# Placement of the attention denominators in PSUM in the mix phase, with the tensor-engine order and waits around them

A Trainium2 kernel in raw Bass, reviewed for correctness before it was run.

## The reference

~~~python
import numpy as np
import jax
import jax.numpy as jnp
def _softmax(x, axis=-1):
    return jax.nn.softmax(x, axis=axis)
def _gelu(x):
    return jax.nn.gelu(x, approximate=True)
def _silu(x):
    return jax.nn.silu(x)
def _sigmoid(x):
    return jax.nn.sigmoid(x)
def _layernorm(x, axis=-1, eps=1e-05):
    m = jnp.mean(x, axis=axis, keepdims=True)
    v = jnp.var(x, axis=axis, keepdims=True)
    return (x - m) / jnp.sqrt(v + eps)
def _scatter_add(tgt, idx, src, axis=0):
    return tgt.at[idx].add(src)
def _segment_sum(src, seg, n):
    return jax.ops.segment_sum(src, seg, n)
kernel_name = 'mk_gps_d1_gnn_r8_fb7c90'
def setup_inputs(seed: int=0):
    np.random.seed(seed)
    _w = jnp.asarray
    def _rec_inputs():
        import jax
        import jax.numpy as jnp
        _gk = jax.random.key(seed)
        x = -0.0003713 + 1 * jax.random.normal(jax.random.fold_in(_gk, 1), (12500, 256), jnp.float32)
        src = jax.random.randint(jax.random.fold_in(_gk, 2), (200000,), 0, 12500, jnp.int32)
        dst = jnp.minimum((12500 * jax.random.uniform(jax.random.fold_in(_gk, 3), (200000,)) ** 2.0).astype(jnp.int32), 99999)
        _o = jnp.argsort(dst, stable=True)
        src = src[_o]
        dst = dst[_o]
        edge_type_16 = jax.random.randint(jax.random.fold_in(_gk, 12), (200000,), 0, 16, jnp.int32)
        return (x, src, dst, edge_type_16)
    x, src, dst, edge_type_16 = _rec_inputs()
    def _L0_gnn_setup():
        import jax, jax.numpy as jnp
        import numpy as np
        N_NODES = 6250
        N_EDGES = 100000
        HDIM = 256
        NUMRELS = 16
        def _gru_cell(x, h, w_ih, w_hh, b_ih, b_hh):
            gi = x @ w_ih.T + b_ih
            gh = h @ w_hh.T + b_hh
            i_r, i_z, i_n = jnp.split(gi, 3, axis=-1)
            h_r, h_z, h_n = jnp.split(gh, 3, axis=-1)
            r = jax.nn.sigmoid(i_r + h_r)
            z = jax.nn.sigmoid(i_z + h_z)
            n = jnp.tanh(i_n + r * h_n)
            return (1.0 - z) * n + z * h
        key = jax.random.key(seed)
        ks = jax.random.split(key, 9)
        h = jax.random.normal(ks[0], (N_NODES, HDIM), dtype=jnp.float32)
        relvectors = jax.random.normal(ks[1], (NUMRELS, HDIM), dtype=jnp.float32)
        s = 1.0 / np.sqrt(HDIM)
        w_ih = jax.random.uniform(ks[2], (3 * HDIM, HDIM), minval=-s, maxval=s, dtype=jnp.float32)
        w_hh = jax.random.uniform(ks[3], (3 * HDIM, HDIM), minval=-s, maxval=s, dtype=jnp.float32)
        b_ih = jax.random.uniform(ks[4], (3 * HDIM,), minval=-s, maxval=s, dtype=jnp.float32)
        b_hh = jax.random.uniform(ks[5], (3 * HDIM,), minval=-s, maxval=s, dtype=jnp.float32)
        edge_src = jax.random.randint(ks[6], (N_EDGES,), 0, N_NODES, dtype=jnp.int32)
        edge_dst = jax.random.randint(ks[7], (N_EDGES,), 0, N_NODES, dtype=jnp.int32)
        edge_rel = jax.random.randint(ks[8], (N_EDGES,), 0, NUMRELS, dtype=jnp.int32)
        return {'h': h, 'relvectors': relvectors, 'w_ih': w_ih, 'w_hh': w_hh, 'b_ih': b_ih, 'b_hh': b_hh, 'edge_src': edge_src, 'edge_dst': edge_dst, 'edge_rel': edge_rel}
    _L0_gnn_all = _L0_gnn_setup()
    _L0_gnn_in = {k: v for k, v in _L0_gnn_all.items() if k in ('relvectors', 'w_ih', 'w_hh', 'b_ih', 'b_hh')}
    del _L0_gnn_all
    def _L0_mix_setup():
        import jax, jax.numpy as jnp
        import numpy as np
        D_MODEL = 256
        NHEAD = 8
        D_HEAD = D_MODEL // NHEAD
        DIM_FF = 1024
        B, L = (4, 2048)
        LN_EPS = 1e-05
        def _layernorm(x, g, b):
            mu = jnp.mean(x, axis=-1, keepdims=True)
            var = jnp.mean((x - mu) ** 2, axis=-1, keepdims=True)
            return (x - mu) * jax.lax.rsqrt(var + LN_EPS) * g + b
        def _phi(x):
            return jnp.where(x > 0, x + 1.0, jnp.exp(x))
        key = jax.random.key(seed)
        ks = jax.random.split(key, 16)
        s_in = 1.0 / np.sqrt(D_MODEL)
        s_ff = 1.0 / np.sqrt(DIM_FF)
        inp = {'x': jax.random.normal(ks[0], (B, L, D_MODEL), dtype=jnp.float32), 'Wq': jax.random.normal(ks[1], (D_MODEL, D_MODEL), dtype=jnp.float32) * s_in, 'bq': jnp.zeros((D_MODEL,), jnp.float32), 'Wk': jax.random.normal(ks[2], (D_MODEL, D_MODEL), dtype=jnp.float32) * s_in, 'bk': jnp.zeros((D_MODEL,), jnp.float32), 'Wv': jax.random.normal(ks[3], (D_MODEL, D_MODEL), dtype=jnp.float32) * s_in, 'bv': jnp.zeros((D_MODEL,), jnp.float32), 'Wo': jax.random.normal(ks[4], (D_MODEL, D_MODEL), dtype=jnp.float32) * s_in, 'bo': jnp.zeros((D_MODEL,), jnp.float32), 'W1': jax.random.normal(ks[5], (D_MODEL, DIM_FF), dtype=jnp.float32) * s_in, 'b1': jnp.zeros((DIM_FF,), jnp.float32), 'W2': jax.random.normal(ks[6], (DIM_FF, D_MODEL), dtype=jnp.float32) * s_ff, 'b2': jnp.zeros((D_MODEL,), jnp.float32), 'ln1_g': jnp.ones((D_MODEL,), jnp.float32), 'ln1_b': jnp.zeros((D_MODEL,), jnp.float32), 'ln2_g': jnp.ones((D_MODEL,), jnp.float32), 'ln2_b': jnp.zeros((D_MODEL,), jnp.float32)}
        return inp
    _L0_mix_all = _L0_mix_setup()
    _L0_mix_in = {k: v for k, v in _L0_mix_all.items() if k in ('Wq', 'bq', 'Wk', 'bk', 'Wv', 'bv', 'Wo', 'bo', 'W1', 'b1', 'W2', 'b2', 'ln1_g', 'ln1_b', 'ln2_g', 'ln2_b')}
    del _L0_mix_all
    def _L0_ffn_setup():
        import jax, jax.numpy as jnp
        import numpy as np
        BN_EPS = 0.001
        def _bn(h, g, b, m, v):
            return g * (h - m) * jax.lax.rsqrt(v + BN_EPS) + b
        key = jax.random.key(seed)
        ks = jax.random.split(key, 8)
        B, F, Df = (256, 64, 256)
        E, H, D = (8, 256, 256)
        s1 = 1.0 / np.sqrt(Df)
        s2 = 1.0 / np.sqrt(H)
        return {'x': jax.random.normal(ks[0], (B, F, Df), jnp.float32), 'Wr': jax.random.normal(ks[1], (Df, E), jnp.float32) * s1, 'br': jnp.zeros((E,), jnp.float32), 'W1': jax.random.normal(ks[2], (E, Df, H), jnp.float32) * s1, 'b1': jnp.zeros((E, H), jnp.float32), 'g1': jnp.ones((E, H), jnp.float32), 'be1': jnp.zeros((E, H), jnp.float32), 'm1': jnp.zeros((E, H), jnp.float32), 'v1': jnp.ones((E, H), jnp.float32), 'W2': jax.random.normal(ks[3], (E, H, H), jnp.float32) * s2, 'b2': jnp.zeros((E, H), jnp.float32), 'g2': jnp.ones((E, H), jnp.float32), 'be2': jnp.zeros((E, H), jnp.float32), 'm2': jnp.zeros((E, H), jnp.float32), 'v2': jnp.ones((E, H), jnp.float32), 'Wo': jax.random.normal(ks[4], (E, H, D), jnp.float32) * s2, 'bo': jnp.zeros((E, D), jnp.float32)}
    _L0_ffn_all = _L0_ffn_setup()
    _L0_ffn_in = {k: v for k, v in _L0_ffn_all.items() if k in ('Wr', 'br', 'W1', 'b1', 'g1', 'be1', 'm1', 'v1', 'W2', 'b2', 'g2', 'be2', 'm2', 'v2', 'Wo', 'bo')}
    del _L0_ffn_all
    return {'x': x, 'src': src, 'dst': dst, 'edge_type_16': edge_type_16, 'L0_gnn_relvectors': _L0_gnn_in['relvectors'], 'L0_gnn_w_ih': _L0_gnn_in['w_ih'], 'L0_gnn_w_hh': _L0_gnn_in['w_hh'], 'L0_gnn_b_ih': _L0_gnn_in['b_ih'], 'L0_gnn_b_hh': _L0_gnn_in['b_hh'], 'L0_mix_Wq': _L0_mix_in['Wq'], 'L0_mix_bq': _L0_mix_in['bq'], 'L0_mix_Wk': _L0_mix_in['Wk'], 'L0_mix_bk': _L0_mix_in['bk'], 'L0_mix_Wv': _L0_mix_in['Wv'], 'L0_mix_bv': _L0_mix_in['bv'], 'L0_mix_Wo': _L0_mix_in['Wo'], 'L0_mix_bo': _L0_mix_in['bo'], 'L0_mix_W1': _L0_mix_in['W1'], 'L0_mix_b1': _L0_mix_in['b1'], 'L0_mix_W2': _L0_mix_in['W2'], 'L0_mix_b2': _L0_mix_in['b2'], 'L0_mix_ln1_g': _L0_mix_in['ln1_g'], 'L0_mix_ln1_b': _L0_mix_in['ln1_b'], 'L0_mix_ln2_g': _L0_mix_in['ln2_g'], 'L0_mix_ln2_b': _L0_mix_in['ln2_b'], 'L0_ffn_Wr': _L0_ffn_in['Wr'], 'L0_ffn_br': _L0_ffn_in['br'], 'L0_ffn_W1': _L0_ffn_in['W1'], 'L0_ffn_b1': _L0_ffn_in['b1'], 'L0_ffn_g1': _L0_ffn_in['g1'], 'L0_ffn_be1': _L0_ffn_in['be1'], 'L0_ffn_m1': _L0_ffn_in['m1'], 'L0_ffn_v1': _L0_ffn_in['v1'], 'L0_ffn_W2': _L0_ffn_in['W2'], 'L0_ffn_b2': _L0_ffn_in['b2'], 'L0_ffn_g2': _L0_ffn_in['g2'], 'L0_ffn_be2': _L0_ffn_in['be2'], 'L0_ffn_m2': _L0_ffn_in['m2'], 'L0_ffn_v2': _L0_ffn_in['v2'], 'L0_ffn_Wo': _L0_ffn_in['Wo'], 'L0_ffn_bo': _L0_ffn_in['bo']}
def reference(x, src, dst, edge_type_16, L0_gnn_relvectors, L0_gnn_w_ih, L0_gnn_w_hh, L0_gnn_b_ih, L0_gnn_b_hh, L0_mix_Wq, L0_mix_bq, L0_mix_Wk, L0_mix_bk, L0_mix_Wv, L0_mix_bv, L0_mix_Wo, L0_mix_bo, L0_mix_W1, L0_mix_b1, L0_mix_W2, L0_mix_b2, L0_mix_ln1_g, L0_mix_ln1_b, L0_mix_ln2_g, L0_mix_ln2_b, L0_ffn_Wr, L0_ffn_br, L0_ffn_W1, L0_ffn_b1, L0_ffn_g1, L0_ffn_be1, L0_ffn_m1, L0_ffn_v1, L0_ffn_W2, L0_ffn_b2, L0_ffn_g2, L0_ffn_be2, L0_ffn_m2, L0_ffn_v2, L0_ffn_Wo, L0_ffn_bo):
    import jax
    import jax.numpy as jnp
    def _L0_gnn_ref(h, relvectors, w_ih, w_hh, b_ih, b_hh, edge_src, edge_dst, edge_rel):
        import jax, jax.numpy as jnp
        import numpy as np
        N_NODES = 6250
        N_EDGES = 100000
        HDIM = 256
        NUMRELS = 16
        def _gru_cell(x, h, w_ih, w_hh, b_ih, b_hh):
            gi = x @ w_ih.T + b_ih
            gh = h @ w_hh.T + b_hh
            i_r, i_z, i_n = jnp.split(gi, 3, axis=-1)
            h_r, h_z, h_n = jnp.split(gh, 3, axis=-1)
            r = jax.nn.sigmoid(i_r + h_r)
            z = jax.nn.sigmoid(i_z + h_z)
            n = jnp.tanh(i_n + r * h_n)
            return (1.0 - z) * n + z * h
        msg = h[edge_src] + relvectors[edge_rel]
        red = jax.ops.segment_sum(msg, edge_dst, num_segments=h.shape[0])
        return _gru_cell(red, h, w_ih, w_hh, b_ih, b_hh)
    def _L0_mix_ref(x, Wq, bq, Wk, bk, Wv, bv, Wo, bo, W1, b1, W2, b2, ln1_g, ln1_b, ln2_g, ln2_b):
        import jax, jax.numpy as jnp
        import numpy as np
        D_MODEL = 256
        NHEAD = 8
        D_HEAD = D_MODEL // NHEAD
        DIM_FF = 1024
        B, L = (4, 2048)
        LN_EPS = 1e-05
        def _layernorm(x, g, b):
            mu = jnp.mean(x, axis=-1, keepdims=True)
            var = jnp.mean((x - mu) ** 2, axis=-1, keepdims=True)
            return (x - mu) * jax.lax.rsqrt(var + LN_EPS) * g + b
        def _phi(x):
            return jnp.where(x > 0, x + 1.0, jnp.exp(x))
        Bq, Lq, _ = x.shape
        q = (x @ Wq + bq).reshape(Bq, Lq, NHEAD, D_HEAD)
        k = (x @ Wk + bk).reshape(Bq, Lq, NHEAD, D_HEAD)
        v = (x @ Wv + bv).reshape(Bq, Lq, NHEAD, D_HEAD)
        q_phi = _phi(q)
        k_phi = _phi(k)
        kv = jnp.einsum('blhd,blhe->bhde', k_phi, v)
        k_sum = k_phi.sum(axis=1)
        z = 1.0 / (jnp.einsum('blhd,bhd->blh', q_phi, k_sum) + 1e-06)
        out = jnp.einsum('blhd,bhde,blh->blhe', q_phi, kv, z)
        out = out.reshape(Bq, Lq, D_MODEL) @ Wo + bo
        x = _layernorm(x + out, ln1_g, ln1_b)
        ff = jax.nn.relu(x @ W1 + b1) @ W2 + b2
        x = _layernorm(x + ff, ln2_g, ln2_b)
        return x
    def _L0_ffn_ref(x, Wr, br, W1, b1, g1, be1, m1, v1, W2, b2, g2, be2, m2, v2, Wo, bo):
        import jax, jax.numpy as jnp
        import numpy as np
        BN_EPS = 0.001
        def _bn(h, g, b, m, v):
            return g * (h - m) * jax.lax.rsqrt(v + BN_EPS) + b
        feat = jnp.mean(x, axis=0)
        w = jax.nn.softmax(feat @ Wr + br, axis=-1)
        h = jnp.einsum('bfd,edh->bfeh', x, W1) + b1
        h = jax.nn.relu(_bn(h, g1, be1, m1, v1))
        h = jnp.einsum('bfeh,ehk->bfek', h, W2) + b2
        h = jax.nn.relu(_bn(h, g2, be2, m2, v2))
        y = jnp.einsum('bfeh,ehd->bfed', h, Wo) + bo
        return jnp.einsum('bfed,fe->bfd', y, w)
    xn = _layernorm(x, axis=-1)
    x = x + _L0_gnn_ref(xn, L0_gnn_relvectors, L0_gnn_w_ih, L0_gnn_w_hh, L0_gnn_b_ih, L0_gnn_b_hh, src, dst, edge_type_16) + _L0_mix_ref(xn[None], L0_mix_Wq, L0_mix_bq, L0_mix_Wk, L0_mix_bk, L0_mix_Wv, L0_mix_bv, L0_mix_Wo, L0_mix_bo, L0_mix_W1, L0_mix_b1, L0_mix_W2, L0_mix_b2, L0_mix_ln1_g, L0_mix_ln1_b, L0_mix_ln2_g, L0_mix_ln2_b)[0]
    x = x + _L0_ffn_ref(_layernorm(x, axis=-1)[None], L0_ffn_Wr, L0_ffn_br, L0_ffn_W1, L0_ffn_b1, L0_ffn_g1, L0_ffn_be1, L0_ffn_m1, L0_ffn_v1, L0_ffn_W2, L0_ffn_b2, L0_ffn_g2, L0_ffn_be2, L0_ffn_m2, L0_ffn_v2, L0_ffn_Wo, L0_ffn_bo)[0]
    return x
_drawn_inputs = setup_inputs
def setup_inputs(seed=0):
    import zlib
    import numpy as np
    out = dict(_drawn_inputs(seed))
    spreads = {'L0_mix_bq': (0.0, 0.8),
     'L0_mix_bk': (0.0, 0.8),
     'L0_mix_bv': (0.0, 0.1),
     'L0_mix_bo': (0.0, 0.1),
     'L0_mix_b1': (0.0, 0.336),
     'L0_mix_b2': (0.0, 0.1),
     'L0_mix_ln1_g': (1.0, 0.2),
     'L0_mix_ln1_b': (0.0, 0.1),
     'L0_mix_ln2_g': (1.0, 0.2),
     'L0_mix_ln2_b': (0.0, 0.1),
     'L0_ffn_br': (0.0, 0.551),
     'L0_ffn_b1': (0.0, 0.772),
     'L0_ffn_g1': (1.0, 0.6),
     'L0_ffn_be1': (0.0, 0.8),
     'L0_ffn_m1': (0.0, 0.78),
     'L0_ffn_v1': (1.0, 0.6),
     'L0_ffn_b2': (0.0, 0.553),
     'L0_ffn_g2': (1.0, 0.6),
     'L0_ffn_be2': (0.0, 0.582),
     'L0_ffn_m2': (0.0, 0.571),
     'L0_ffn_v2': (1.0, 0.6),
     'L0_ffn_bo': (0.0, 0.414)}
    factors = {'L0_gnn_b_ih': 8.0,
     'L0_gnn_b_hh': 8.0,
     'L0_mix_Wq': 8.0,
     'L0_mix_Wk': 8.0,
     'L0_mix_Wv': 8.0}
    for name, (base, spread) in spreads.items():
        noise = np.random.default_rng([zlib.crc32(name.encode()), seed]).standard_normal(out[name].shape)
        drawn = base * np.exp(spread * noise) if base else spread * noise
        out[name] = jnp.asarray(drawn.astype(out[name].dtype))
    for name, factor in factors.items():
        out[name] = (out[name] * factor).astype(out[name].dtype)
    return out
~~~

## The kernel before

This version failed with a data race:

~~~text
PsumBankConflict: PSUM bank conflict (core 0): PE WRITE(mix_ps_seg) and the earlier DVE READ(mix_ps_seg) both use PSUM bank 6, partitions 0-31, and nothing orders them: the earlier instruction is DVE instruction #1129 and engine PE is only synchronized with DVE instructions through #1128. Two engines may not access one 2048-byte PSUM bank within the same 32-partition quadrant at the same time, reads included and whether or not their bytes overlap (here partitions 0-127 on DVE and 0-127 on PE): the bank is one single-ported RAM per partition and the hardware does not arbitrate. On trn2 the NEFF runs to completion and NRT reports TRAINIUM_NC_ERROR_TYPE_PSUM_COLLISION (NRT_EXEC_COMPLETED_WITH_ERR, code 1004), a colliding read can return corrupted data and a colliding Activation or DVE write is mostly dropped; measured for every pairing of a PE write, an Activation read or write and a DVE read or write in one block, clean across quadrants and across banks. Order the two with a semaphore wait, or put them on different banks. (neuron-cc's scheduler fences such pairs, in a pass concourse does not run; Tile serializes the accesses to each PSUM bank.)
Prior Instruction I-9859 : DVE TensorTensor out=[dt.float32@keep_red_set:R[DVE_tmp_9872][[27200, 128], [1, 272]]] in=[dt.float32@mix_ps_seg_set:R[DVE_tmp_9866][[1024, 128], [1, 272]], dt.float32@keep_red_set:R[DVE_tmp_9872][[27200, 128], [1, 272]]] op=AluOpType.add  update:S[mix_added]++1
[cut]
~~~

Parts that the change does not touch are left out, as marked.

~~~python
from contextlib import ExitStack
import concourse.bass as bass
from concourse import mybir
ALU = mybir.AluOpType
ACT = mybir.ActivationFunctionType
AX = mybir.AxisListType
F32 = mybir.dt.float32
F32R = mybir.dt.float32r
F16 = mybir.dt.float16
I32 = mybir.dt.int32
P = 128
N, D = 12500, 256
KT = D // P
TPG = 4
G = TPG * P
GROUPS = -(-N // G)
PAIRS = GROUPS // 2
NP = GROUPS * G
TILES = NP // P
E = 200000
SC = 4
RING = 4
SA, SB = 2, 14
SUPER = GROUPS * (SA + SB)
EP = SUPER * SC * P
RELS = 16
FF = 1024
FT = FF // P
HD = 32
HPT = P // HD
NE = 8
LN_EPS = 1e-5
BN_EPS = 1e-3
DEN_EPS = 1e-6
PAIR = 2048.0
RT = N // P + 1
RW = D + RELS
MW = 2 * D + RELS
VALID = N - (GROUPS - 1) * G
NEWTON = 3
RSQRT_OPS = 1 + 3 * NEWTON
NORM_OPS = 4 + RSQRT_OPS + 1
STAT_OPS = 4 + RSQRT_OPS + 1
assert GROUPS % 2 == 1 and EP >= E and TILES <= P
assert 2 * SA % RING == 0 and 2 * SB % RING == 0 and SB == 10 + TPG
def wait(eng, sem, value):
    if not isinstance(value, int) or value > 0:
        eng.wait_ge(sem, value)
def each_group(eng, group):
    group(0, 0, 0, True)
    group(1, 1, 0, True)
    with eng.Fori(1, PAIRS) as i:
        group(i * 2, 0, i, True)
        group(i * 2 + 1, 1, i, True)
    group(GROUPS - 1, 0, PAIRS, False)
def rsqrt(dve, y, v, t, done, base):
# ... lines 57 to 100 left out
class Names:
    def __init__(self, nc, ctx, phase):
        self.nc, self.ctx, self.phase = nc, ctx, phase
    def sb(self, name, shape, dt):
        return self.ctx.enter_context(self.nc.sbuf_tensor(f"{self.phase}_{name}", shape, dt))
    def ps(self, name, shape):
        return self.ctx.enter_context(self.nc.psum_tensor(f"{self.phase}_ps_{name}", shape, F32))
    def sem(self, name):
        return self.ctx.enter_context(self.nc.semaphore(f"{self.phase}_{name}"))
def norm_phase(nc, a, d, keep):
    with ExitStack() as ctx:
# ... lines 112 to 133 left out
        with nc.Block() as block:
            @block.sync
            def _(sp):
# ... lines 137 to 139 left out
                def group(g, u, i, more):
# ... lines 141 to 146 left out
                    sp.dma_start(d["xnT"][g], xT[u][:, :, :]).then_inc(xT_out[u], 16)
                    if not (isinstance(g, int) and g == 0):
                        pairs(g - 1, 1 - u)
                    if not more:
                        pairs(g, u)
                def pairs(g, u):
# ... lines 153 to 162 left out
            def _(dve):
                dve.wait_ge(const_in, 32)
                dve.tensor_reduce(ends[:, 0, :], dst[:, :, :], AX.X, ALU.max)
                dve.tensor_reduce(ends[:, 1, :], dst[:, :, :], AX.X, ALU.min, negate=True
                                  ).then_inc(ends_done, 1)
                def group(g, u, i, more):
# ... lines 169 to 172 left out
                    norm_rows(dve, xn[u], x[u], w, normed, g * NORM_OPS)
                    if isinstance(g, int) and g == 0:
                        return
                    low_half(g - 1, 1 - u)
                    if not more:
                        low_half(g, u)
                def low_half(g, u):
# ... lines 180 to 216 left out
                each_group(pe, group)
            @block.scalar
            def _(act):
                def group(g, u, i, more):
                    act.wait_ge(normed, (g + 1) * NORM_OPS)
                    wait(act, pair_out[u], 16 * i)
                    act.activation(pair[u][:, :, 1, :], xn[u][:, :, :], ACT.Copy, scale=PAIR
                                   ).then_inc(high_done, 1)
                    act.wait_ge(turned, g + 1)
                    wait(act, xT_out[u], 16 * i)
                    for k in range(KT):
                        ins = act.activation(xT[u][:, k, :], psT[u][:, k, :], ACT.Copy)
                    ins.then_inc(xT_done, 1)
                each_group(act, group)
class Super:
    def __init__(self, start, steps, i, k, u, q):
        self.s = i * steps + (start + k)
        self.ring, self.turn = (start + k) % RING, i * (steps // RING) + (start + k) // RING
        self.i, self.u, self.q = i, u, q
def super_a(i, u, q):
    return Super(0, 2 * SA, i, SA * u + q, u, q)
def super_b(i, u, q):
    return Super(GROUPS * SA, 2 * SB, i, SB * u + q, u, q)
ATT = 1 + STAT_OPS + 2
END = 1 + STAT_OPS + 1
def mix_phase(nc, a, d, keep):
    with ExitStack() as ctx:
        m = Names(nc, ctx, "mix")
        wkv = m.sb("wkv", [P, KT, 2 * D], F32)
        wq = m.sb("wq", [P, KT, D], F32)
        wo = m.sb("wo", [P, KT, D], F32)
        w1 = m.sb("w1", [P, KT, FF], F32)
        w2 = m.sb("w2", [P, FT, D], F32)
        bkv = m.sb("bkv", [P, 2 * D], F32)
        row5 = m.sb("row5", [P, 5, D], F32)
        row_bo, row_n1b, row_b2, row_g2, row_g1 = (row5[:, c, :] for c in range(5))
        row_res = row_n1b
        col = m.sb("col", [P, 3 * KT + FT], F32)
        bq, g1, n1b, b1 = (col[:, 0:KT], col[:, KT:2 * KT], col[:, 2 * KT:3 * KT], col[:, 3 * KT:])
        kvb = m.sb("kvb", [P, KT, P], F32)
        ksb = m.sb("ksb", [P, KT, HPT], F32)
        rec = m.sb("rec", [P, TPG, KT, HPT], F32)
        edge_a = [m.sb(f"edge_a{u}", [P, SA, 3, SC], I32) for u in range(2)]
        edge_b = [m.sb(f"edge_b{u}", [P, SB, 3, SC], I32) for u in range(2)]
        msg = [m.sb(f"msg{r}", [P, SC, MW], F16) for r in range(RING)]
        hot = m.sb("hot", [P, 2, SC, P], F16)
        xT = [m.sb(f"xT{u}", [P, KT, G], F32) for u in range(2)]
        xn = m.sb("xn", [P, TPG, D], F32)
        ex = m.sb("ex", [P, G], F32)
        qphi = m.sb("qphi", [P, KT, G], F32)
        x1T = m.sb("x1T", [P, KT, G], F32)
        h = m.sb("h", [P, FT, G], F32)
        out0 = m.sb("out", [P, TPG, D], F32)
        w, w2nd = norm_work(m.sb), norm_work(m.sb, "2nd_")
        out = [out0[:, :, :], wkv[:, :, :].rearrange("p k (a d) -> p (k a) d", a=2)]
        aT = [bkv[:, :], ex[:, :]]
        attn = qphi[:, :, :].rearrange("p k (a d) -> p (k a) d", a=2)
        kb = [h[:, r, 0:D] for r in (0, 1)]
        va = [h[:, 2 + r, 0:KT * (P + 2)].rearrange("p (b c) -> p b c", b=KT) for r in (0, 1)]
        kex = [h[:, 4 + r, 0:D] for r in (0, 1)]
        kre = [h[:, 4 + r, D:2 * D] for r in (0, 1)]
        kphi = [h[:, 6 + r, 0:D] for r in (0, 1)]
        zero = qphi[:, 0, 0:P]
        pa = [m.ps(f"pa{r}", [P, G]) for r in range(2)]
        pb = m.ps("pb", [P, TPG, D])
        pc = m.ps("pc", [P, TPG, D])
        pbf = pb[:, :, :].rearrange("p (b j) d -> p b (j d)", b=2)
        pcf = pc[:, :, :].rearrange("p (b j) d -> p b (j d)", b=2)
        ring = [pbf[:, 0, :], pbf[:, 1, :], pa[0][:, :], pa[1][:, :]]
        seg = m.ps("seg", [P, 2, 2 * D])
        den = seg[:, 0, RW:RW + TPG * KT * HPT].rearrange("p (j b h) -> p j b h", j=TPG, b=KT)
        acc = pcf[:, 0, 0:KT * (P + 2)].rearrange("p (b c) -> p b c", b=KT)
        w_in = m.sem("w_in")
        edge_a_in = [m.sem(f"edge_a_in{u}") for u in range(2)]
        edge_b_in = [m.sem(f"edge_b_in{u}") for u in range(2)]
        gathered = [m.sem(f"gathered{r}") for r in range(RING)]
        gather_go = m.sem("gather_go")
        hot_ready = m.sem("hot_ready")
        summed = m.sem("summed")
        added = m.sem("added")
        super_done = m.sem("super_done")
        xT_in = [m.sem(f"xT_in{u}") for u in range(2)]
        xn_in = m.sem("xn_in")
        set_up = m.sem("set_up")
        kv_mm, kv_bias, kv_act, kphi_done, acc_mm = (
            m.sem(n) for n in ("kv_mm", "kv_bias", "kv_act", "kphi_done", "acc_mm"))
        heads_done = m.sem("heads_done")
        q_mm, q_act, qphi_done, nd_mm, rec_done, attn_done, turn_mm, aT_done, wo_mm = (
            m.sem(n) for n in ("q_mm", "q_act", "qphi_done", "nd_mm", "rec_done", "attn_done",
                               "turn_mm", "aT_done", "wo_mm"))
        att_norm, end_norm = m.sem("att_norm"), m.sem("end_norm")
        xn_bo, att, x1_mm, x1T_done, ff1_mm, h_done, ff2_mm, end, stored = (
            m.sem(n) for n in ("xn_bo", "att", "x1_mm", "x1T_done", "ff1_mm", "h_done", "ff2_mm",
                               "end", "stored"))
        N_W = 16 * 10
        with nc.Block() as block:
            @block.sync
            def _(sp):
                def edges_a(g, u):
                    sp.dma_start(edge_a[u][:, :, :, :], a["edges_a"][g]).then_inc(edge_a_in[u], 16)
                def edges_b(g, u):
                    sp.dma_start(edge_b[u][:, :, :, :], a["edges_b"][g]).then_inc(edge_b_in[u], 16)
                edges_a(0, 0)
                edges_b(0, 0)
                sp.dma_start(xT[0][:, :, :], d["xnT"][0]).then_inc(xT_in[0], 16)
                def group_a(g, u, i, more):
                    if more:
                        wait(sp, super_done, SA * g)
                        edges_a(g + 1, 1 - u)
                        wait(sp, kv_mm, TPG * g)
                        sp.dma_start(xT[1 - u][:, :, :], d["xnT"][g + 1]).then_inc(xT_in[1 - u], 16)
                    else:
                        sp.wait_ge(kv_mm, TPG * g)
                        sp.dma_start(xT[1][:, :, :], d["xnT"][0]).then_inc(xT_in[1], 16)
                        sp.dma_start(xn[:, :, :], rows(d["xn"], 0)).then_inc(xn_in, 16)
                each_group(sp, group_a)
                sp.wait_ge(q_mm, KT)
                sp.dma_start(xT[1][:, :, :], d["xnT"][1]).then_inc(xT_in[1], 16)
                def group_b(g, u, i, more):
                    if more:
                        wait(sp, super_done, 0 if isinstance(g, int) and g == 0
                             else g * SB + GROUPS * SA)
                        edges_b(g + 1, 1 - u)
                        sp.wait_ge(att, ATT * (g + 1))
                        sp.wait_ge(x1_mm, g + 1)
                        sp.dma_start(xn[:, :, :], rows(d["xn"], g + 1)).then_inc(xn_in, 16)
                    if not (isinstance(g, int) and g >= GROUPS - 2):
                        sp.wait_ge(q_mm, KT * (g + 2))
                        sp.dma_start(xT[1][:, :, :], d["xnT"][g + 2]).then_inc(xT_in[1], 16)
                    if not (isinstance(g, int) and g == 0):
                        sp.wait_ge(end, END * g)
                        sp.dma_start(rows(d["mid"], g - 1), out[1 - u]).then_inc(stored, 16)
                each_group(sp, group_b)
                sp.wait_ge(xT_in[1], 16 * (PAIRS + GROUPS + 1))
                sp.wait_ge(end, END * GROUPS)
                sp.dma_start(rows(d["mid"], GROUPS - 1), out[0]).then_inc(stored, 16)
                sp.wait_ge(stored, 16 * GROUPS)
            @block.gpsimd
            def _(pool):
                def gather(c, edge, edge_in):
                    pool.wait_ge(edge_in[c.u], 16 * (c.i + 1))
# ... lines 358 to 373 left out
            def _(pe):
                visit = pe.alloc_register("pe_visit")
                pe.reg_mov(visit, 0)
                pe.sem_inc(summed, 1)
                def segment(c):
                    count = pe.value_load(keep["reach"][0:1, bass.ds(c.s, 1), 1], min_val=1,
                                          max_val=RT)
                    with pe.Fori(0, count):
                        v = pe.snap(visit)
                        pe.wait_ge(gathered[c.ring], 16 * SC * (c.turn + 1))
                        pe.wait_ge(hot_ready, v + 1)
                        pe.wait_ge(added, v + 1)
                        to = seg[:, bass.ds(v % 2, 1), :].rearrange("p a d -> p (a d)")
                        on = hot[:, bass.ds(v % 2, 1), :, :].rearrange("p a c n -> p (a c) n")
                        for k in range(SC):
                            pe.matmul(to[:, 0:RW], on[:, k, :], msg[c.ring][:, k, D:MW],
                                      start=(k == 0), stop=False)
                            ins = pe.matmul(to[:, 0:D], on[:, k, :], msg[c.ring][:, k, 0:D],
                                            start=False, stop=(k == SC - 1))
                        ins.then_inc(summed, 1)
                        pe.reg_add(visit, visit, 1)
                    pe.drain().then_inc(super_done, 1)
                pe.wait_ge(w_in, N_W)
                pe.wait_ge(set_up, 1)
                pe.matmul(pcf[:, 0, 0:KT * (P + 2)], zero, wkv[:, 0, 0:KT * (P + 2)],
                          start=True, stop=False, skip_group_check=True)
                def group_a(g, u, i, more):
                    pe.wait_ge(xT_in[u], 16 * (i + 1))
                    def project(j):
                        wait(pe, kv_bias, TPG * g + j - 1)
                        for k in range(KT):
                            ins = pe.matmul(pa[j % 2][:, :], xT[u][:, k, j * P:(j + 1) * P],
                                            wkv[:, k, :], start=(k == 0), stop=(k == KT - 1))
                        ins.then_inc(kv_mm, 1)
                    def accumulate(j):
                        n = P if more else max(0, min(P, VALID - j * P))
                        if n == 0:
                            return
                        pe.wait_ge(kphi_done, TPG * g + j + 1)
                        last = not more and j == (VALID - 1) // P
                        for b in range(KT):
                            ins = pe.matmul(acc[:, b, 0:P + 1], kphi[j % 2][0:n, b * P:(b + 1) * P],
                                            va[j % 2][0:n, b, 0:P + 1], start=False, stop=last,
                                            skip_group_check=True)
                        ins.then_inc(acc_mm, 1)
                    project(0)
                    project(1)
                    segment(super_a(i, u, 0))
                    accumulate(0)
                    project(2)
                    accumulate(1)
                    project(3)
                    segment(super_a(i, u, 1))
                    accumulate(2)
                    accumulate(3)
                each_group(pe, group_a)
                def query(g, b):
                    if b == 0:
                        pe.wait_ge(xT_in[1], 16 * (PAIRS + 1 + g))
                        wait(pe, q_act, KT * g)
                        wait(pe, h_done, FT * (g - 1))
                    for k in range(KT):
                        ins = pe.matmul(pa[b][:, :], wq[:, k, b * P:(b + 1) * P], xT[1][:, k, :],
                                        start=(k == 0), stop=(k == KT - 1))
                    ins.then_inc(q_mm, 1)
                def attend(g):
                    pe.wait_ge(qphi_done, KT * (g + 1))
                    wait(pe, end, END * (g - 2) + 1)
                    for j in range(TPG):
                        for b in range(KT):
                            q = qphi[:, b, j * P:(j + 1) * P]
                            pe.matmul(pc[:, j, b * P:(b + 1) * P], q, kvb[:, b, :], start=True,
                                      stop=True, skip_group_check=True)
                            ins = pe.matmul(den[:, j, b, :], q, ksb[:, b, :], start=True, stop=True,
                                            skip_group_check=True)
                    ins.then_inc(nd_mm, 1)
                def turn_attention(g):
                    pe.wait_ge(attn_done, g + 1)
                    for k in range(KT):
                        for j in range(TPG):
                            ins = pe.transpose(pcf[:, k, j * P:(j + 1) * P],
                                               attn[:, j, k * P:(k + 1) * P], keep["ident"][:, :])
                    ins.then_inc(turn_mm, 1)
                def project_out(g):
                    pe.wait_ge(aT_done, KT * (g + 1))
                    if not (isinstance(g, int) and g == 0):
                        pe.wait_ge(h_done, FT * (g - 1) + FT - 2)
                    for j in range(TPG):
                        for k in range(KT):
                            ins = pe.matmul(pb[:, j, :], aT[k][:, j * P:(j + 1) * P], wo[:, k, :],
                                            start=(k == 0), stop=(k == KT - 1))
                    ins.then_inc(wo_mm, 1)
                def turn(g):
                    pe.wait_ge(att_norm, g + 1)
                    for k in range(KT):
                        for j in range(TPG):
                            ins = pe.transpose(pbf[:, k, j * P:(j + 1) * P], xn[:, j, k * P:(k + 1) * P],
                                               keep["ident"][:, :])
                    ins.then_inc(x1_mm, 1)
                def feed(g, f, more):
                    if f == 0:
                        pe.wait_ge(x1T_done, KT * (g + 1))
                    if f == 2:
                        if more:
                            pe.wait_ge(q_act, KT * (g + 2))
                        else:
                            pe.wait_ge(h_done, FT * g)
                    if f >= 4:
                        pe.wait_ge(h_done, FT * g + f - 3)
                    for k in range(KT):
                        ins = pe.matmul(ring[f % 4], w1[:, k, f * P:(f + 1) * P], x1T[:, k, :],
                                        start=(k == 0), stop=(k == KT - 1))
                    ins.then_inc(ff1_mm, 1)
                def feed_back(g, j, more):
                    if j == 0:
                        pe.wait_ge(h_done, FT * (g + 1))
                        if more:
                            pe.wait_ge(aT_done, KT * (g + 2))
                        wait(pe, end, END * (g - 1) + 1)
                    for k in range(FT):
                        ins = pe.matmul(pc[:, j, :], h[:, k, j * P:(j + 1) * P], w2[:, k, :],
                                        start=(k == 0), stop=(k == FT - 1))
                    if j == TPG - 1:
                        ins.then_inc(ff2_mm, 1)
                pe.wait_ge(heads_done, 1)
                query(0, 0)
                query(0, 1)
                attend(0)
                turn_attention(0)
                project_out(0)
                def group_b(g, u, i, more):
                    turn(g)
                    segment(super_b(i, u, 0))
                    if more:
                        query(g + 1, 0)
                    segment(super_b(i, u, 1))
                    if more:
                        query(g + 1, 1)
                    segment(super_b(i, u, 2))
                    feed(g, 0, more)
                    feed(g, 1, more)
                    segment(super_b(i, u, 3))
                    feed(g, 2, more)
                    feed(g, 3, more)
                    segment(super_b(i, u, 4))
                    if more:
                        attend(g + 1)
                    segment(super_b(i, u, 5))
                    feed(g, 4, more)
                    feed(g, 5, more)
                    segment(super_b(i, u, 6))
                    if more:
                        turn_attention(g + 1)
                    feed(g, 6, more)
                    segment(super_b(i, u, 7))
                    feed(g, 7, more)
                    segment(super_b(i, u, 8))
                    if more:
                        project_out(g + 1)
                    segment(super_b(i, u, 9))
                    for j in range(TPG):
                        feed_back(g, j, more)
                        segment(super_b(i, u, 10 + j))
                each_group(pe, group_b)
            @block.scalar
            def _(act):
                feats = "(k p) n -> p k n"
                for t, src in ((wkv[:, :, :], a["w_kv"].rearrange(feats, p=P)),
                               (bkv[:, :], a["b_kv"].partition_broadcast(P)),
                               (keep["iota"][:, :], a["iota"].partition_broadcast(P)),
                               (keep["base"][:, :], a["tile_base"].partition_broadcast(P)),
                               (wq[:, :, :], a["w_q"].rearrange(feats, p=P)),
                               (wo[:, :, :], a["w_o"].rearrange(feats, p=P)),
                               (w1[:, :, :], a["w_ff1"].rearrange(feats, p=P)),
                               (w2[:, :, :], a["w_ff2"].rearrange(feats, p=P)),
                               (row5[:, :, :], a["mix_rows"].partition_broadcast(P)),
                               (col[:, :], a["mix_cols"])):
                    act.dma_start(t, src).then_inc(w_in, 16)
# ... lines 552 to 560 left out
                def query_act(g):
                    wait(act, wo_mm, g)
                    for b in range(KT):
                        act.wait_ge(q_mm, KT * g + b + 1)
                        wait(act, qphi_done, KT * g + b)
                        act.activation(ex[:, :], pa[b][:, :], ACT.Exp, bias=bq[:, b:b + 1])
                        act.activation(qphi[:, b, :], pa[b][:, :], ACT.Relu, bias=bq[:, b:b + 1]
                                       ).then_inc(q_act, 1)
                def turn_out(g):
# ... lines 570 to 582 left out
                def group_b(g, u, i, more):
                    act.wait_ge(x1_mm, g + 1)
                    wait(act, ff1_mm, FT * g)
                    for k in range(KT):
                        act.activation(x1T[:, k, :], pbf[:, k, :], ACT.Identity, scale=g1[:, k:k + 1],
# ... lines 588 to 590 left out
                    wait(act, ff2_mm, g)
                    for f in range(FT):
                        if f == 6:
                            if more:
                                turn_out(g + 1)
                        act.wait_ge(ff1_mm, FT * g + f + 1)
                        act.activation(h[:, f, :], ring[f % 4], ACT.Relu, bias=b1[:, f:f + 1]
                                       ).then_inc(h_done, 1)
                        if f == 5 and not (isinstance(g, int) and g == 0):
                            apply_norm(out[1 - u], w2nd, end, END * (g - 1) + 1 + STAT_OPS, end_norm)
                    if more:
# ... lines 602 to 605 left out
            def _(dve):
# ... lines 607 to 613 left out
                dve.memset(zero, 0.0)
                dve.memset(kvb[:, :, :], 0.0)
                dve.memset(ksb[:, :, :], 0.0)
                dve.memset(seg[:, 1, 0:RW], 0.0)
                for r in range(2):
                    ins = dve.memset(va[r][:, :, P:P + 2], 1.0)
# ... lines 620 to 623 left out
                def add_last(v):
# ... lines 625 to 627 left out
                    red = keep["red"][:, bass.ds(t, 1), :].rearrange("p a d -> p (a d)")
                    was = seg[:, bass.ds((v + 1) % 2, 1), 0:RW].rearrange("p a d -> p (a d)")
                    dve.tensor_tensor(red, was, red, ALU.add).then_inc(added, 1)
                def load_reach(s):
                    dve.load([tile, count], keep["reach"][0:1, bass.ds(s, 1), :]
                             .rearrange("p a d -> p (a d)"))
                def segment(c, edge, edge_in, last_one=False):
# ... lines 635 to 641 left out
                    with dve.Fori(0, visits):
# ... lines 643 to 652 left out
                        dve.reg_add(tile, tile, 1)
                    if not last_one:
                        load_reach(c.s + 1)
                def group_a(g, u, i, more):
                    def bias(j):
                        dve.wait_ge(kv_mm, TPG * g + j + 1)
                        wait(dve, kv_act, TPG * g + j - 1)
                        wait(dve, acc_mm, TPG * g + j - 1)
                        dve.tensor_tensor(kb[j % 2], pa[j % 2][:, 0:D], bkv[:, 0:D], ALU.add)
                        dve.tensor_tensor(va[j % 2][:, :, 0:P],
                                          pa[j % 2][:, D:2 * D].rearrange("p (b c) -> p b c", b=KT),
                                          bkv[:, D:2 * D].rearrange("p (b c) -> p b c", b=KT),
                                          ALU.add).then_inc(kv_bias, 1)
                    def phi(j):
                        dve.wait_ge(kv_act, TPG * g + j + 1)
                        dve.scalar_tensor_tensor(kphi[j % 2], kex[j % 2], 1.0, kre[j % 2],
                                                 ALU.min, ALU.add).then_inc(kphi_done, 1)
                    if isinstance(g, int) and g == 0:
                        load_reach(0)
                    segment(super_a(i, u, 0), edge_a, edge_a_in)
# ... lines 673 to 683 left out
                for b in range(KT):
                    for r in range(0, P, HD):
                        dve.tensor_copy(kvb[r:r + HD, b, r:r + HD], acc[r:r + HD, b, r:r + HD])
                        ins = dve.tensor_copy(ksb[r:r + HD, b, r // HD:r // HD + 1],
                                              acc[r:r + HD, b, P:P + 1])
                ins.then_inc(heads_done, 1)
                def query_phi(g, b):
                    dve.wait_ge(q_act, KT * g + b + 1)
                    dve.scalar_tensor_tensor(qphi[:, b, :], ex[:, :], 1.0, qphi[:, b, :],
                                             ALU.min, ALU.add).then_inc(qphi_done, 1)
                def attention(g):
                    dve.wait_ge(nd_mm, g + 1)
                    dve.tensor_scalar(rec[:, :, :, :], den, DEN_EPS, None, ALU.add).then_inc(rec_done, 1)
                    dve.wait_ge(rec_done, 2 * g + 1)
                    dve.reciprocal(rec[:, :, :, :], rec[:, :, :, :]).then_inc(rec_done, 1)
                    dve.wait_ge(rec_done, 2 * g + 2)
                    dve.tensor_tensor(attn.rearrange("p j (h c) -> p (j h) c", c=HD),
                                      pc[:, :, :].rearrange("p j (h c) -> p (j h) c", c=HD),
                                      rec[:, :, :, :].rearrange("p j b h -> p (j b h)").unsqueeze(2)
                                      .broadcast_to([P, TPG * KT * HPT, HD]), ALU.mult
                                      ).then_inc(attn_done, 1)
                def residual(g):
# ... lines 706 to 708 left out
                def result_in(g, u):
                    dve.wait_ge(ff2_mm, g + 1)
                    dve.wait_ge(att, ATT * (g + 1))
                    dve.tensor_tensor(out[u], pc[:, :, :], out[u], ALU.add).then_inc(end, 1)
                def result_norm(g, u):
                    dve.wait_ge(end, END * g + 1)
# ... lines 715 to 730 left out
                def group_b(g, u, i, more):
                    zeroth = isinstance(g, int) and g == 0
                    def edges(q):
                        segment(super_b(i, u, q), edge_b, edge_b_in, not more and q == SB - 1)
                    edges(0)
                    if not zeroth:
                        result_in(g - 1, 1 - u)
                    dve.wait_ge(att_norm, g + 1)
# ... lines 739 to 752 left out
                    edges(4)
                    if not zeroth:
                        result_norm(g - 1, 1 - u)
                    edges(5)
                    if more:
                        attention(g + 1)
                    for q in (6, 7, 8):
                        edges(q)
                    if not zeroth:
                        result_gain(g - 1, 1 - u)
                    edges(9)
# ... lines 764 to 773 left out
def gru_phase(nc, a, d, keep):
    with ExitStack() as ctx:
# ... lines 776 to 811 left out
        with nc.Block() as block:
# ... lines 813 to 839 left out
            def _(pe):
                pe.wait_ge(c_in, 64)
                pe.wait_ge(w_split, 2)
                def messages(g):
# ... lines 844 to 851 left out
                    for b in range(KT):
                        pe.matmul(p_red[:, b, :], rel[:, b * P:(b + 1) * P], relT[:, :],
                                  start=True, stop=False)
                        for j in range(TPG):
                            ins = pe.matmul(p_red[:, b, j * P:(j + 1) * P],
# ... lines 857 to 859 left out
                def group(g, u, i, more):
                    if isinstance(g, int) and g == 0:
                        messages(0)
                    pe.wait_ge(x_low, KT * (g + 1))
# ... lines 864 to 894 left out
            def _(act):
# ... lines 896 to 899 left out
                def take(g, u, i):
                    wait(act, red_mm, g)
                    act.activation(red[:, :, :], keep["red"][:, bass.ds(g * TPG, TPG), 0:D], ACT.Copy,
                                   scale=1.0 / PAIR)
                    act.activation(relc[:, :, :], keep["red"][:, bass.ds(g * TPG, TPG), D:RW],
                                   ACT.Copy).then_inc(copied, 1)
                    act.wait_ge(relT_mm, g + 1)
# ... lines 907 to 914 left out
                def group(g, u, i, more):
                    if isinstance(g, int) and g == 0:
                        take(0, 0, 0)
                    halves(g, u, i)
# ... lines 919 to 983 left out
def experts_phase(nc, a, d, keep):
    with ExitStack() as ctx:
        m = Names(nc, ctx, "moe")
        LAYERS = 3
# ... lines 988 to 1027 left out
        SOFTMAX = 5
        ACC = 1 + NE
        n_w = LAYERS * NE
        with nc.Block() as block:
# ... lines 1032 to 1055 left out
            def _(pe):
                def passes(out, wt, act, first, last):
                    for n, (p, q) in enumerate(((wt[0], act[0]), (wt[0], act[1]), (wt[1], act[0]))):
                        ins = pe.matmul(out, p, q, start=(first and n == 0), stop=(last and n == 2))
                    return ins
                def turn(g, u):
# ... lines 1062 to 1082 left out
                def biases(g):
                    pe.wait_ge(gateT_done, g + 1)
                    wait(pe, acc_done, ACC * g)
                    for j in range(TPG):
                        ins = pe.matmul(p_y[:, j, :], gateT[:, j * P:(j + 1) * P], bo[:, :],
                                        start=True, stop=True)
                    ins.then_inc(bias_mm, 1)
                def layer1(g, u, e):
# ... lines 1091 to 1128 left out
                def group(g, u, i, more):
                    for e in range(NE):
# ... lines 1131 to 1140 left out
                        layer3(g, e)
                        if more and e == 2:
                            turn(g + 1, 1 - u)
                        if more and e == 3:
                            route(g + 1, 1 - u)
                        if more and e == 5:
                            turn_gates(g + 1, 1 - u)
                each_group(pe, group)
            @block.scalar
            def _(act):
# ... lines 1151 to 1156 left out
                def take_f(g, u):
                    act.wait_ge(f_mm, g + 1)
                    if isinstance(g, int) is False or g >= 1:
                        wait(act, h_mm[0], KT * NE * (g - 1))
                    for k in range(KT):
# ... lines 1162 to 1188 left out
                def group(g, u, i, more):
                    for e in range(NE):
# ... lines 1191 to 1196 left out
                        elif more:
                            layer(1, g + 1, 0)
                        if more and e == 2:
                            take_f(g + 1, 1 - u)
                        if more and e == 3:
                            exponent(g + 1, 1 - u)
                        if more and e == 5:
                            take_gates(g + 1)
                each_group(act, group)
            @block.vector
            def _(dve):
# ... lines 1208 to 1285 left out
                def group(g, u, i, more):
                    for e in range(NE):
# ... lines 1288 to 1297 left out
                        sum_expert(g, u, e)
                        if more and e == 1:
                            norm(g + 1, 1 - u, i if u == 0 else i + 1)
                        if more and e == 2:
                            low_f(g + 1, 1 - u)
                        if more and e == 3:
                            softmax_a(g + 1)
                            softmax_b(g + 1, 1 - u)
                each_group(dve, group)
def build(nc, a):
    d = {"xn": nc.dram_tensor("xn_rows", (NP, D), F32).ap(),
         "xnT": nc.dram_tensor("xn_turned", (GROUPS + 1, P, KT, G), F32).ap(),
         "pairs": nc.dram_tensor("xn_pairs", (NP, 2 * D), F16).ap(),
         "mid": nc.dram_tensor("mid_rows", (NP, D), F32).ap(),
         "all": nc.dram_tensor("all_rows", (NP, D), F32).ap()}
    with ExitStack() as ctx:
# ... lines 1314 to 1316 left out
        with ExitStack() as sums:
# ... lines 1318 to 1320 left out
            keep["reach"] = s.sb("reach", [P, SUPER, 2], I32)
            keep["red"] = s.sb("red", [P, TILES, RW], F32)
            norm_phase(nc, a, d, keep)
            mix_phase(nc, a, d, keep)
            gru_phase(nc, a, d, keep)
        experts_phase(nc, a, d, keep)
def kernel(x, src, dst, edge_type_16, **w):
# ... lines 1328 to 1342 left out
    M, F, R = "L0_mix_", "L0_ffn_", "L0_gnn_"
# ... lines 1344 to 1371 left out
    aps = {k: nc.dram_tensor(f"in_{k}", v.shape, mybir.dt.from_np(v.dtype), kind="ExternalInput").ap()
           for k, v in arrays.items()}
    aps["out"] = nc.dram_tensor("out", (NP, D), F32, kind="ExternalOutput").ap()
# ... lines 1375 to 1378 left out
~~~

## The change

The attention denominators shared a PSUM bank with one half of the double-buffered segment sum, which the vector engine reads at its own pace. The change moves `den` to the first 32 columns of `pa[1]`, a bank whose users (query projection, feed-forward steps 3 and 7) run in a known order around `attend`. `attend` now issues all numerator matmuls into `pc` first, waits until the activation of step 3 has emptied `pa[1]`, and then writes the denominators. Step 7 waits until the vector engine has read them before it uses the bank again.

~~~diff
--- before.py
+++ after.py
@@ -283,9 +283,9 @@
         pbf = pb[:, :, :].rearrange("p (b j) d -> p b (j d)", b=2)
         pcf = pc[:, :, :].rearrange("p (b j) d -> p b (j d)", b=2)
         ring = [pbf[:, 0, :], pbf[:, 1, :], pa[0][:, :], pa[1][:, :]]
         seg = m.ps("seg", [P, 2, 2 * D])
-        den = seg[:, 0, RW:RW + TPG * KT * HPT].rearrange("p (j b h) -> p j b h", j=TPG, b=KT)
+        den = pa[1][:, 0:TPG * KT * HPT].rearrange("p (j b h) -> p j b h", j=TPG, b=KT)
         acc = pcf[:, 0, 0:KT * (P + 2)].rearrange("p (b c) -> p b c", b=KT)
         w_in = m.sem("w_in")
         edge_a_in = [m.sem(f"edge_a_in{u}") for u in range(2)]
         edge_b_in = [m.sem(f"edge_b_in{u}") for u in range(2)]
@@ -440,13 +440,16 @@
                     pe.wait_ge(qphi_done, KT * (g + 1))
                     wait(pe, end, END * (g - 2) + 1)
                     for j in range(TPG):
                         for b in range(KT):
-                            q = qphi[:, b, j * P:(j + 1) * P]
-                            pe.matmul(pc[:, j, b * P:(b + 1) * P], q, kvb[:, b, :], start=True,
+                            pe.matmul(pc[:, j, b * P:(b + 1) * P], qphi[:, b, j * P:(j + 1) * P], kvb[:, b, :], start=True,
                                       stop=True, skip_group_check=True)
-                            ins = pe.matmul(den[:, j, b, :], q, ksb[:, b, :], start=True, stop=True,
-                                            skip_group_check=True)
+                    if not (isinstance(g, int) and g == 0):
+                        pe.wait_ge(h_done, FT * (g - 1) + 4)
+                    for j in range(TPG):
+                        for b in range(KT):
+                            ins = pe.matmul(den[:, j, b, :], qphi[:, b, j * P:(j + 1) * P], ksb[:, b, :],
+                                            start=True, stop=True, skip_group_check=True)
                     ins.then_inc(nd_mm, 1)
                 def turn_attention(g):
                     pe.wait_ge(attn_done, g + 1)
                     for k in range(KT):
@@ -477,8 +480,10 @@
                         if more:
                             pe.wait_ge(q_act, KT * (g + 2))
                         else:
                             pe.wait_ge(h_done, FT * g)
+                    if f == FT - 1 and more:
+                        pe.wait_ge(rec_done, 2 * g + 3)
                     if f >= 4:
                         pe.wait_ge(h_done, FT * g + f - 3)
                     for k in range(KT):
                         ins = pe.matmul(ring[f % 4], w1[:, k, f * P:(f + 1) * P], x1T[:, k, :],
~~~

## The check

The check is the build for the chip, then a run in the instruction-level simulator with its race detector on. The run must end, and the outputs must be finite and agree with the reference within bounds. The ways it can end:

A. it passes
B. a data race: two accesses to the same memory (SBUF, PSUM or DRAM) that nothing orders, a PSUM bank conflict among them
C. a semaphore race: a wait that different increments can meet, or an increment or clear that is not ordered with a wait and can change what the wait sees
D. deadlock or hang: instructions wait on each other for ever, whether the build finds the cycle, the simulator stops, or the run times out
E. NaN or inf turns up in an output or on the way
F. wrong values: finite, but they differ from the reference by more than the check allows
G. a read of memory that was never written or still holds another tile's data, or an access out of bounds
H. the build refuses the kernel: no space, an operand or instruction that the hardware rules do not allow, or a check of the builder such as low-precision accumulation
I. the chip stops the program with an error

## The review, before the run

**The old fault.** After visit v the tensor engine knows the vector engine only through that visit's one-hot. The next vector instruction, `add_last`, may still be reading `seg[(v+1) % 2]`. When that half was bank 6, the `den` write in `attend` met it. The segment matmuls themselves wait on `added`, so they are not the conflict. With `den` gone, only `segment` (PE) and `add_last` (DVE), plus the setup memset, are seen touching `seg`.

**The new bank, `pa[1]`, in tensor-engine order for group g.** The writers are `query(g+1,1)`, `feed(g,3)`, `den` of `attend(g+1)`, `feed(g,7)`, then `query(g+2,1)`.
- `query(g+1,1)` to `feed(g,3)`: `feed(g,2)` waits `q_act >= KT*(g+2)`, so both ScalarE reads are finished.
- `feed(g,3)` to `den`: called with g+1, the new wait is `h_done >= FT*g + 4`. That is exactly the activations f = 0..3, so f = 3 has read `pa[1]`.
- `den` to `feed(g,7)`: `rec_done >= 2*g + 3`. `attention(g+1)` raises `rec_done` to 2(g+1)+1 = 2g+3 with the `tensor_scalar` that reads `den`. `turn_attention(g+1)` had already waited for `attn_done`, so this is doubly covered.
- `feed(g,7)` to `query(g+2,1)`: `query(g+2,0)` waits `h_done >= FT*(g+1)`.

**Edges of the loop.**
- `attend(0)` skips the `h_done` wait. Its `qphi_done >= 2` follows the vector engine's wait on `q_act`, so ScalarE has left `pa[1]`.
- `query(1,1)` follows `turn_attention(0)`, which waits `attn_done >= 1`, after the `den` read.
- `attend(1)` waits for 4, which is correct.
- The last group has no `attend`; its step 7 skips `rec_done` and keeps `h_done >= FT*g + 4`.

**VectorE against ScalarE on that bank.** The Trainium skill's PSUM page makes two reads by different engines on one bank and quadrant a collision too. ScalarE f = 3 → `h_done` → PE → `nd_mm` → VectorE orders one side. VectorE → `rec_done` → PE → `ff1_mm` → ScalarE f = 7 orders the other.

**Deadlock.** The new wait in `attend(g+1)` needs ScalarE to finish f = 0..3. Their inputs, `feed(g,0..3)`, were issued earlier on PE. In the visible f loop, ScalarE waits for `apply_norm` only after f = 5 and for `turn_out` only at f = 6. `query_act(g+1)` must come before f = 2 already, because `feed(g,2)` waits on it. The `rec_done` wait is already met when reached. No cycle found.

**`qphi` and `pc`.** `attn` aliases `qphi`, and the `den` matmuls now read `qphi` later. `nd_mm` still sits on the last of them, so `attention` cannot overwrite `qphi` early. `pc` keeps its `end` wait.

**Accumulation state.** Each `den` matmul has `start=True, stop=True`. Clearing written-bits does not clear data, and no other group is open in `pa[1]`: steps 3 and 7 and the query all close theirs. The eight small outputs cover all 32 columns, so nothing unwritten is read.

**Shapes and build.** `den` keeps its [P, 4, 2, 4] shape, `pa[1]` is one 512-column bank, and no tensor or semaphore was added. The two extra waits use ordinary expressions of g.

**Other banks in this phase.** `pb`: `project_out(g+1)` waits for h 0..5, and `turn` follows `att_norm`. `pc`: `feed_back` waits for `aT_done` and `end`. Both hold.

**Numerics.** The same products go to another address.

**Least trusted.** What the previous run never reached: most of the later `group_b` trips in this arrangement, the last group, and the two phases after mix, of which only parts are visible. Within the change, the `h_done` count in `attend` carries the most weight, and it is exact.

A 0.80, B 0.07, C 0.02, D 0.03, E 0.01, F 0.04, G 0.01, H 0.01, I 0.01

Forecast: A.

## The result

The version passed the check.

## Why

**What the earlier run decides.** The version before stopped at a conflict on bank 6: a PE write to `mix_ps_seg` against DVE instruction #1129. That DVE instruction is an add that raises `mix_added`, and in the printed lines only `add_last` issues one. PE was synchronised through #1128, the instruction just before. The text naming the PE instruction is cut. The old `den` lay in `seg[:, 0, ...]`, and it had no wait on `added` of its own. Moving it was the change, and the next run passed, so `den` is the natural reading of that PE write.

**The tenants of `pa[1]`.** `den` now shares the bank with `query(.., 1)` and with feed steps 3 and 7, because `ring[3]` is `pa[1]`. `project` in `group_a` uses it too, but PE issues all of `group_a` before the first query. During group g the PE order is `query(g+1, 1)`, `feed(g, 3)`, `attend(g + 1)`, `feed(g, 7)`.

**Step 3 to `den`.** The ordering line is `pe.wait_ge(h_done, FT * (g - 1) + 4)`. Called with g+1 it asks for 8g + 4, which is reached when the activations f = 0 to 3 are done. The value has no slack:
- With 3, nothing visible would order the ScalarE read of step 3 before the `den` write.
- With 5, the wait stands in `attend`, ahead of `feed(g, 4)` in PE order. PE would wait for activation f = 4, which waits for that later feed, and both would stop.

Neither variant was run.

**`den` to step 7.** `attention(g+1)` raises `rec_done` to 2g + 3 with the instruction that reads `den`, and `pe.wait_ge(rec_done, 2 * g + 3)` asks for that. In this order `turn_attention(g + 1)` has already waited for `attn_done`, which comes later still on VectorE. The new wait is therefore a second cover. A count of 2g + 5 would have hung: it needs `attend(g+2)`, which PE issues later (not run).

**`qphi` and the completion signal.** `attn` aliases `qphi`, and the `den` matmuls now read `qphi` after all numerators. `ins.then_inc(nd_mm, 1)` follows the second loop, so it belongs to the last `den` matmul. Left on the numerator loop, it would have let `attention` read `den` early and overwrite `qphi` while PE still read it (not run).

**First and last trips.** `attend(0)` skips the `h_done` wait. It waits for two `qphi_done`, and each of those follows VectorE's wait on `q_act`, so ScalarE has left `pa[1]`. The last group calls no `attend`, and `f == FT - 1 and more` skips `rec_done` there.

**VectorE against ScalarE.** Their reads of `pa[1]` are ordered through PE: activation 3, `h_done`, `den`, `nd_mm`, VectorE read; then `rec_done`, `feed(g, 7)`, `ff1_mm`, activation 7.

**Accumulation.** Each `den` matmul opens and closes its own group, and no other group is open in that bank at that point. The eight outputs of four columns fill all 32.

**Not settled.** No run leaves out either new wait, so what each of them is needed for, the second being a second cover, is argued from code only. The count at which `added` starts lies in lines left out, as do parts of the later phases; for those only the pass speaks. What the extra wait costs in time is not shown.

## On a chip

The Trainium skill's PSUM page says that the chip neither arbitrates nor stalls on a bank collision but reports an error and may return wrong data, so freedom from conflict rests on the waits traced in the code. No chip run of this version is shown; run time and the chip's own rounding remain open.

## The review in hindsight

The forecast was right. The deciding step was to list the users of `pa[1]` in tensor-engine order and count each handover: "the new wait is `h_done >= FT*g + 4`. That is exactly the activations f = 0..3". It also checked ScalarE against VectorE on the bank, and it noticed that the `rec_done` wait is already met through `attn_done`.

Its account of the old fault, that PE knew VectorE only through the one-hot, fits the tool's numbers #1128 and #1129, though the code of that part is left out.

One thing was left short. The deadlock paragraph shows that 4 can be reached, but not that it is also the largest safe value: `feed(g, 4)` comes after `attend(g + 1)` in PE order, so 5 would hang. The lines for that were visible.

## What to carry to other kernels

When a small PSUM result moves into another bank, list every user of the new bank in program order and count the wait at each handover, between two readers on different engines as well. The Trainium skill's PSUM page makes read against read a collision too.

A wait added in the middle of an engine's stream has an upper bound as well as a lower one: it must cover the last reader, and it must not ask for work that depends on an instruction the same engine issues later.

When a loop of matmuls is split in two, check that the completion increment sits on the last one, above all where the consumer overwrites an operand.
